# First full version of a raw Bass kernel for an RGCN layer and a sheaf layer: five engine programs, hand-placed semaphores, and one large SBUF buffer used for several purposes

A Trainium2 kernel in raw Bass, reviewed for correctness before it was run.

## The reference

~~~python
import numpy as np
import jax
import jax.numpy as jnp
def _softmax(x, axis=-1):
    return jax.nn.softmax(x, axis=axis)
def _gelu(x):
    return jax.nn.gelu(x, approximate=True)
def _silu(x):
    return jax.nn.silu(x)
def _sigmoid(x):
    return jax.nn.sigmoid(x)
def _layernorm(x, axis=-1, eps=1e-05):
    m = jnp.mean(x, axis=axis, keepdims=True)
    v = jnp.var(x, axis=axis, keepdims=True)
    return (x - m) / jnp.sqrt(v + eps)
def _scatter_add(tgt, idx, src, axis=0):
    return tgt.at[idx].add(src)
def _segment_sum(src, seg, n):
    return jax.ops.segment_sum(src, seg, n)
kernel_name = 'mk_gnn_resnorm_d2_gnn_r8_70e4b8'
def setup_inputs(seed: int=0):
    np.random.seed(seed)
    _w = jnp.asarray
    def _rec_inputs():
        import jax
        import jax.numpy as jnp
        _gk = jax.random.key(seed)
        x = 0.0004528 + 0.9998 * jax.random.normal(jax.random.fold_in(_gk, 1), (12500, 16), jnp.float32)
        src = jax.random.randint(jax.random.fold_in(_gk, 2), (400000,), 0, 12500, jnp.int32)
        dst = jax.random.randint(jax.random.fold_in(_gk, 3), (400000,), 0, 12500, jnp.int32)
        _o = jnp.argsort(dst, stable=True)
        src = src[_o]
        dst = dst[_o]
        edge_type_8 = jax.random.randint(jax.random.fold_in(_gk, 12), (400000,), 0, 8, jnp.int32)
        return (x, src, dst, edge_type_8)
    x, src, dst, edge_type_8 = _rec_inputs()
    def _L0_gnn_setup():
        import jax, jax.numpy as jnp
        import numpy as np
        NUM_ENTITIES = 12500
        NUM_RELATIONS = 8
        NUM_CLASSES = 16
        HIDDEN = 16
        NUM_EDGES = 400000
        def rgcn_conv(x, src, dst, edge_type, W, root, bias):
            num_nodes = x.shape[0]
            x_src = x[src]
            msg = jnp.zeros((src.shape[0], W.shape[2]), x.dtype)
            for r in range(NUM_RELATIONS):
                msg = msg + jnp.where((edge_type == r)[:, None], x_src @ W[r], jnp.zeros((), x.dtype))
            cnt = jnp.zeros((num_nodes, NUM_RELATIONS), x.dtype).at[dst, edge_type].add(1.0)
            norm = 1.0 / jnp.maximum(cnt[dst, edge_type], 1.0)
            agg = jax.ops.segment_sum(msg * norm[:, None], dst, num_segments=num_nodes)
            return agg + x @ root + bias
        key = jax.random.key(seed)
        ks = jax.random.split(key, 9)
        s = 1.0 / np.sqrt(HIDDEN)
        edge_index = jax.random.randint(ks[0], (2, NUM_EDGES), 0, NUM_ENTITIES, dtype=jnp.int32)
        edge_type = jax.random.randint(ks[1], (NUM_EDGES,), 0, NUM_RELATIONS, dtype=jnp.int32)
        return {'embed': jax.random.normal(ks[2], (NUM_ENTITIES, HIDDEN), jnp.float32), 'W1': jax.random.normal(ks[3], (NUM_RELATIONS, HIDDEN, HIDDEN), jnp.float32) * s, 'root1': jax.random.normal(ks[4], (HIDDEN, HIDDEN), jnp.float32) * s, 'b1': jnp.zeros((HIDDEN,), jnp.float32), 'W2': jax.random.normal(ks[5], (NUM_RELATIONS, HIDDEN, NUM_CLASSES), jnp.float32) * s, 'root2': jax.random.normal(ks[6], (HIDDEN, NUM_CLASSES), jnp.float32) * s, 'b2': jnp.zeros((NUM_CLASSES,), jnp.float32), 'edge_index': edge_index, 'edge_type': edge_type}
    _L0_gnn_all = _L0_gnn_setup()
    _L0_gnn_in = {k: v for k, v in _L0_gnn_all.items() if k in ('W1', 'root1', 'b1', 'W2', 'root2', 'b2')}
    del _L0_gnn_all
    def _L1_gnn_setup():
        import jax, jax.numpy as jnp
        import numpy as np
        STALK_DIM = 16
        N_NODES = 6250
        N_EDGES = 50000
        HIDDEN = 64
        key = jax.random.key(seed)
        k1, k2, k3, k4 = jax.random.split(key, 4)
        d = STALK_DIM
        x = jax.random.normal(k1, (N_NODES, d), dtype=jnp.float32)
        edge_index = jax.random.randint(k2, (2, N_EDGES), 0, N_NODES, dtype=jnp.int64)
        W1 = jax.random.normal(k3, (HIDDEN, 2 * d), dtype=jnp.float32) * (1.0 / np.sqrt(2 * d))
        b1 = jnp.zeros((HIDDEN,), dtype=jnp.float32)
        W2 = jax.random.normal(k4, (d, HIDDEN), dtype=jnp.float32) * (1.0 / np.sqrt(HIDDEN))
        b2 = jnp.zeros((d,), dtype=jnp.float32)
        return {'x': x, 'edge_index': edge_index, 'W1': W1, 'b1': b1, 'W2': W2, 'b2': b2}
    _L1_gnn_all = _L1_gnn_setup()
    _L1_gnn_in = {k: v for k, v in _L1_gnn_all.items() if k in ('W1', 'b1', 'W2', 'b2')}
    del _L1_gnn_all
    return {'x': x, 'src': src, 'dst': dst, 'edge_type_8': edge_type_8, 'L0_gnn_W1': _L0_gnn_in['W1'], 'L0_gnn_root1': _L0_gnn_in['root1'], 'L0_gnn_b1': _L0_gnn_in['b1'], 'L0_gnn_W2': _L0_gnn_in['W2'], 'L0_gnn_root2': _L0_gnn_in['root2'], 'L0_gnn_b2': _L0_gnn_in['b2'], 'L1_gnn_W1': _L1_gnn_in['W1'], 'L1_gnn_b1': _L1_gnn_in['b1'], 'L1_gnn_W2': _L1_gnn_in['W2'], 'L1_gnn_b2': _L1_gnn_in['b2']}
def reference(x, src, dst, edge_type_8, L0_gnn_W1, L0_gnn_root1, L0_gnn_b1, L0_gnn_W2, L0_gnn_root2, L0_gnn_b2, L1_gnn_W1, L1_gnn_b1, L1_gnn_W2, L1_gnn_b2):
    import jax
    import jax.numpy as jnp
    def _L0_gnn_ref(embed, W1, root1, b1, W2, root2, b2, edge_index, edge_type):
        import jax, jax.numpy as jnp
        import numpy as np
        NUM_ENTITIES = 12500
        NUM_RELATIONS = 8
        NUM_CLASSES = 16
        HIDDEN = 16
        NUM_EDGES = 400000
        def rgcn_conv(x, src, dst, edge_type, W, root, bias):
            num_nodes = x.shape[0]
            x_src = x[src]
            msg = jnp.zeros((src.shape[0], W.shape[2]), x.dtype)
            for r in range(NUM_RELATIONS):
                msg = msg + jnp.where((edge_type == r)[:, None], x_src @ W[r], jnp.zeros((), x.dtype))
            cnt = jnp.zeros((num_nodes, NUM_RELATIONS), x.dtype).at[dst, edge_type].add(1.0)
            norm = 1.0 / jnp.maximum(cnt[dst, edge_type], 1.0)
            agg = jax.ops.segment_sum(msg * norm[:, None], dst, num_segments=num_nodes)
            return agg + x @ root + bias
        src, dst = (edge_index[0], edge_index[1])
        h = rgcn_conv(embed, src, dst, edge_type, W1, root1, b1)
        h = jax.nn.relu(h)
        h = rgcn_conv(h, src, dst, edge_type, W2, root2, b2)
        return jax.nn.log_softmax(h, axis=1)
    def _L1_gnn_ref(x, edge_index, W1, b1, W2, b2):
        import jax, jax.numpy as jnp
        import numpy as np
        STALK_DIM = 16
        N_NODES = 6250
        N_EDGES = 50000
        HIDDEN = 64
        d = x.shape[1]
        n = x.shape[0]
        src, dst = (edge_index[0], edge_index[1])
        xs, xd = (x[src], x[dst])
        def reflection(a, b):
            h = jax.nn.relu(jnp.concatenate([a, b], axis=1) @ W1.T + b1)
            return h @ W2.T + b2
        def householder(v):
            vn = v / jnp.maximum(jnp.linalg.norm(v, axis=1, keepdims=True), 1e-12)
            return jnp.eye(d, dtype=v.dtype)[None] - 2.0 * vn[:, :, None] * vn[:, None, :]
        F_s = householder(reflection(xs, xd))
        F_d = householder(reflection(xd, xs))
        L_sd = -jnp.einsum('eki,ekj->eij', F_s, F_d)
        ones_e = jnp.ones(src.shape[0], dtype=x.dtype)
        deg = jnp.zeros(n, dtype=x.dtype).at[src].add(ones_e).at[dst].add(ones_e)
        deg_inv_sqrt = 1.0 / jnp.sqrt(jnp.maximum(deg, 1e-05))
        coef = deg_inv_sqrt[src] * deg_inv_sqrt[dst]
        msg_s = coef[:, None] * jnp.einsum('eij,ej->ei', L_sd, xd)
        msg_d = coef[:, None] * jnp.einsum('eji,ej->ei', L_sd, xs)
        out = x - jnp.zeros_like(x).at[src].add(msg_s) - jnp.zeros_like(x).at[dst].add(msg_d)
        return jax.nn.relu(out)
    edge_index = jnp.stack([src, dst])
    x = _layernorm(x + _L0_gnn_ref(x, L0_gnn_W1, L0_gnn_root1, L0_gnn_b1, L0_gnn_W2, L0_gnn_root2, L0_gnn_b2, edge_index, edge_type_8), axis=-1)
    x = _layernorm(x + _L1_gnn_ref(x, edge_index, L1_gnn_W1, L1_gnn_b1, L1_gnn_W2, L1_gnn_b2), axis=-1)
    return x
_drawn_inputs = setup_inputs
def setup_inputs(seed=0):
    import zlib
    import numpy as np
    out = dict(_drawn_inputs(seed))
    spreads = {'L0_gnn_b1': (0.0, 0.1),
     'L0_gnn_b2': (0.0, 0.1),
     'L1_gnn_b1': (0.0, 0.713),
     'L1_gnn_b2': (0.0, 0.363)}
    factors = {}
    for name, (base, spread) in spreads.items():
        noise = np.random.default_rng([zlib.crc32(name.encode()), seed]).standard_normal(out[name].shape)
        drawn = base * np.exp(spread * noise) if base else spread * noise
        out[name] = jnp.asarray(drawn.astype(out[name].dtype))
    for name, factor in factors.items():
        out[name] = (out[name] * factor).astype(out[name].dtype)
    return out
~~~

## The kernel

A first version; none has passed the check yet.

The kernel computes two relational graph convolutions, a log-softmax residual with layer norm, then a sheaf diffusion layer with a second residual norm. Edges are sorted by `dst`, so each group of 3200 edges is reduced by one-hot matmuls into a 128-node window whose base is read from `first_i`; a flag chooses a slower all-windows path if a group does not fit. Sums over `src` go through de-duplicated accumulating scatters into five DRAM tables that are added at the end. `big` holds the relation counts first, the sheaf scratch next and the five returned tables last, so that everything fits in SBUF.

~~~python
import numpy as np
import concourse.bass as bass
from concourse import mybir
from contextlib import ExitStack
P = 128
N, D, R, E = 12500, 16, 8, 400000
TG = 25
GE = P * TG
NG = E // GE
UNITS = [(0, 13), (13, 25)]
UMAX = 13
W = 128
NB = -(-N // P)
NP = NB * P
NW = NP // W
NACC = NP + W
CB = 7
CN = CB * P
NC = NB // CB
HID = 64
ROW = D + 1
NT = 5
TROWS = NP + P
CHUNKS = [[(0, 4), (4, 8), (8, 12), (12, 13)], [(0, 4), (4, 8), (8, 12)]]
NCH = sum(len(c) for c in CHUNKS)
PER_TABLE = [[len(range(k, b - a, NT)) for k in range(NT)] for a, b in UNITS]
T_GROUP = [sum(p[k] for p in PER_TABLE) for k in range(NT)]
assert GE * NG == E and NC * CB == NB
class Chain:
    def __init__(self, eng, sem):
        self.eng, self.sem, self.n = eng, sem, 0
    def do(self, ins):
        ins.then_inc(self.sem, 1)
        self.n += 1
    def wait(self):
        self.eng.wait_ge(self.sem, self.n)
    def restart(self):
        if self.n:
            self.wait()
            self.eng.sem_clear(self.sem)
            self.n = 0
def build(nc, x, src, dst, et, l0w1, l0r1, l0b1, l0w2, l0r2, l0b2, l1w1, l1b1, l1w2, l1b2, out):
    f32, i32, bf16 = mybir.dt.float32, mybir.dt.int32, mybir.dt.bfloat16
    ALU, ACT = mybir.AluOpType, mybir.ActivationFunctionType
    AX = mybir.AxisListType.X
    RMAX = bass.bass_isa.ReduceOp.max
    ctx = ExitStack()
    with ctx:
        def sb(name, shape, dt=f32):
            return ctx.enter_context(nc.sbuf_tensor(name, shape, dt))
        def sem(name):
            return ctx.enter_context(nc.semaphore(name))
        h_table = nc.dram_tensor("h_table", [NP, D], f32).ap()
        x1_table = nc.dram_tensor("x1_table", [NP, ROW], f32).ap()
        sums = [nc.dram_tensor(f"sums{k}", [TROWS, D], f32).ap() for k in range(NT)]
        src_i = sb("src_i", [P, NG, TG], i32)
        dst_i = sb("dst_i", [P, NG, TG], i32)
        typ_i = sb("typ_i", [P, NG, TG], i32)
        agg = sb("agg", [P, NACC])
        big = sb("big", [P, NACC])
        cnt = big[0:R, :]
        ident = sb("ident", [P, P])
        iota_w = sb("iota_w", [P, P])
        iota_r = sb("iota_r", [P, R])
        before = sb("before", [P, P])
        expand = sb("expand", [R, P])
        band = sb("band", [R, P])
        ones = sb("ones", [P, P])
        dump = sb("dump", [P, 1])
        first_i = sb("first_i", [1, NG], i32)
        first_f = sb("first_f", [1, NG])
        base_tab = sb("base_tab", [P, NG + NW])
        wrel = [sb(f"wrel{k}", [P, D]) for k in range(2)]
        root = [sb(f"root{k}", [ROW, D]) for k in range(2)]
        w_hid = sb("w_hid", [2 * ROW, 2 * HID])
        b_hid = sb("b_hid", [2 * HID, 1])
        w_out = sb("w_out", [2 * HID, 2 * D])
        b_out = sb("b_out", [P, 2 * D])
        x_node = sb("x_node", [P, NB, D])
        h_node = sb("h_node", [P, NB, D])
        deg = sb("deg", [P, NB])
        stat = [sb(f"stat{k}", [P, NB]) for k in range(2)]
        cnt_c = sb("cnt_c", [R, CN])
        inv_c = sb("inv_c", [R, CN])
        agg_c = sb("agg_c", [P, CN])
        xs_c = sb("xs_c", [P, CB, D])
        xT_c = sb("xT_c", [ROW, CN])
        idx_s = [sb(f"idx_s{u}", [P, UMAX], i32) for u in range(2)]
        idx_d = [sb(f"idx_d{u}", [P, UMAX], i32) for u in range(2)]
        xx = [sb(f"xx{u}", [P, UMAX, 2 * ROW]) for u in range(2)]
        rel = sb("rel", [P, UMAX])
        dst_hot = sb("dst_hot", [P, UMAX, W])
        typ_hot = sb("typ_hot", [P, UMAX, R])
        typ_x = sb("typ_x", [P, UMAX, R, D])
        same = sb("same", [P, UMAX, P])
        same_b = sb("same_b", [P, UMAX, P])
        lo_hot = sb("lo_hot", [P, UMAX, P], bf16)
        hi_hot = sb("hi_hot", [P, UMAX, NB], bf16)
        lo_i = sb("lo_i", [P, UMAX], i32)
        hi_i = sb("hi_i", [P, UMAX], i32)
        red = sb("red", [P, 2])
        red_all = sb("red_all", [P, 2])
        flag_f = sb("flag_f", [1, 2])
        flag_i = sb("flag_i", [1, 1], i32)
        place = [0]
        def carve(*shape):
            size = int(np.prod(shape))
            v = big[:, place[0]:place[0] + size]
            place[0] += size
            names = "abc"[:len(shape)]
            if len(shape) == 1:
                return v
            return v.rearrange(f"p ({' '.join(names)}) -> p {' '.join(names)}", **dict(zip(names, shape)))
        vv = carve(UMAX, 2, D)
        xw = carve(UMAX, 2, D)
        m1 = carve(UMAX, 2, D)
        m2 = carve(UMAX, 2, D)
        m3 = carve(UMAX, D)
        msg = [carve(UMAX, 2, D) for _ in range(2)]
        n2 = carve(UMAX, 2)
        cc = carve(UMAX, 2)
        pv = carve(UMAX, 2)
        rv = carve(UMAX, 2)
        av = carve(UMAX, 2)
        bv = carve(UMAX, 2)
        qv = carve(UMAX)
        srcf = carve(UMAX)
        nbef = carve(UMAX)
        fidx = carve(UMAX)
        xT = [carve(4 * P) for _ in range(2)]
        hid = [carve(4 * P) for _ in range(2)]
        msum = [carve(UMAX, D) for _ in range(2)]
        idx_o = [carve(UMAX).bitcast(i32) for _ in range(2)]
        assert place[0] <= NACC
        tab = [big[:, k * NB * D:(k + 1) * NB * D] for k in range(NT)]
        z_node = x_node
        bank = [ctx.enter_context(nc.psum_tensor(f"bank{k}", [P, 512], f32)) for k in range(8)]
        ps_acc, ps_cnt, ps_hist = bank[0], bank[1], bank[2]
        ps_E = [bank[3], bank[4]]
        ps_xT = [bank[5], bank[6]]
        ps_o = bank[7]
        ps_t = [bank[1], bank[2]]
        ps_h = [bank[3], bank[4]]
        ps_v, ps_r, ps_s = bank[5], bank[6], bank[7]
        s_consts = sem("s_consts")
        s_iota = sem("s_iota")
        s_zeroed = sem("s_zeroed")
        s_loaded = sem("s_loaded")
        s_first = sem("s_first")
        s_row = sem("s_row")
        s_red = sem("s_red")
        s_redall = sem("s_redall")
        s_flag = sem("s_flag")
        s_tick = sem("s_tick")
        s_xfree = [sem(f"s_xfree{u}") for u in range(2)]
        s_idx = sem("s_idx")
        s_gat = [sem(f"s_gat{u}") for u in range(2)]
        s_gatc = [sem(f"s_gatc{u}") for u in range(2)]
        s_hot = sem("s_hot")
        s_acc = sem("s_acc")
        s_hhot = sem("s_hhot")
        s_hist = sem("s_hist")
        s_inv = sem("s_inv")
        s_E = sem("s_E")
        s_aggc = sem("s_aggc")
        s_xsc = sem("s_xsc")
        s_xTp = sem("s_xTp")
        s_xTc = sem("s_xTc")
        s_node = sem("s_node")
        s_hnode = sem("s_hnode")
        s_htab = sem("s_htab")
        s_ztab = sem("s_ztab")
        s_table = [sem(f"s_table{k}") for k in range(NT)]
        s_exp = sem("s_exp")
        s_act = sem("s_act")
        s_tr = sem("s_tr")
        s_xt = sem("s_xt")
        s_hp = sem("s_hp")
        s_hs = sem("s_hs")
        s_vd = sem("s_vd")
        s_vfree = sem("s_vfree")
        s_rr = sem("s_rr")
        s_rused = sem("s_rused")
        s_same = sem("s_same")
        s_msg = sem("s_msg")
        s_sp = sem("s_sp")
        s_ms = sem("s_ms")
        s_idxo = sem("s_idxo")
        s_scat = [sem(f"s_scat{u}") for u in range(2)]
        s_end = sem("s_end")
        s_sums = sem("s_sums")
        s_out = sem("s_out")
        s_vch = sem("s_vch")
        NLOAD = 24
        block = ctx.enter_context(nc.Block())
        groups = "(g p j) -> p g j"
        def blocks(ap):
            return ap.rearrange("(b p) d -> p b d", p=P)
        @block.sync
        def _(sp):
            def load(o, i):
                sp.dma_start(o, i, allow_slow_non_contiguous=True).then_inc(s_loaded, 16)
                loads.append(1)
            loads = []
            sp.dma_start(first_i[0:1, :], dst.rearrange("(o g e) -> o g e", o=1, e=GE)[:, :, 0],
                         allow_slow_non_contiguous=True).then_inc(s_first, 16)
            load(dst_i[:, :, :], dst.rearrange(groups, p=P, j=TG))
            load(src_i[:, :, :], src.rearrange(groups, p=P, j=TG))
            load(typ_i[:, :, :], et.rearrange(groups, p=P, j=TG))
            sp.wait_ge(s_zeroed, 1)
            load(x_node[:, 0:NB - 1, :], blocks(x[0:(NB - 1) * P, :]))
            load(x_node[0:N - (NB - 1) * P, NB - 1, :], x[(NB - 1) * P:N, :])
            for k, (w, r, b) in enumerate(((l0w1, l0r1, l0b1), (l0w2, l0r2, l0b2))):
                load(wrel[k][:, :], w.rearrange("r d f -> (r d) f"))
                load(root[k][0:D, :], r)
                load(root[k][D:ROW, :], b.rearrange("(o f) -> o f", o=1))
            w1T = l1w1.rearrange("h k -> k h")
            for half, (a, b) in enumerate(((0, ROW), (ROW, 0))):
                load(w_hid[a:a + D, half * HID:(half + 1) * HID], w1T[0:D, :])
                load(w_hid[b:b + D, half * HID:(half + 1) * HID], w1T[D:2 * D, :])
                load(b_hid[half * HID:(half + 1) * HID, :], l1b1.rearrange("(h o) -> h o", o=1))
                load(w_out[half * HID:(half + 1) * HID, half * D:(half + 1) * D], l1w2.rearrange("d h -> h d"))
                load(b_out[:, half * D:(half + 1) * D], l1b2.partition_broadcast(P))
            for k in range(NT):
                load(sums[k].rearrange("(p f) d -> p (f d)", p=P), agg[:, 0:TROWS * D // P])
            assert len(loads) == NLOAD + 2, len(loads)
            sp.wait_ge(s_hnode, NC)
            sp.dma_start(blocks(h_table), h_node[:, :, :]).then_inc(s_htab, 16)
            sp.wait_ge(s_ztab, 1)
            sp.dma_start(blocks(x1_table)[:, :, 0:D], x_node[:, :, :]).then_inc(s_htab, 16)
            sp.dma_start(blocks(x1_table)[:, :, D], deg[:, :], allow_slow_non_contiguous=True).then_inc(s_htab, 16)
            sp.wait_ge(s_end, 1)
            for k in range(NT):
                sp.dma_start(tab[k].rearrange("p (b d) -> p b d", d=D), blocks(sums[k][0:NP, :])).then_inc(s_sums, 16)
            sp.wait_ge(s_out, 1)
            sp.dma_start(blocks(out[0:(NB - 1) * P, :]), x_node[:, 0:NB - 1, :]).then_inc(s_out, 16)
            sp.dma_start(out[(NB - 1) * P:N, :], x_node[0:N - (NB - 1) * P, NB - 1, :]).then_inc(s_out, 16)
            sp.wait_ge(s_out, 33)
        LOADED = 16 * (NLOAD + 2)
        @block.gpsimd
        def _(pool):
            iota = nc.gpsimd.iota
            iota(ident[:, :], [[1, P]], base=0, channel_multiplier=-1,
                 allow_small_or_imprecise_dtypes=True).then_inc(s_iota, 1)
            iota(iota_w[:, :], [[1, P]], base=0, channel_multiplier=0,
                 allow_small_or_imprecise_dtypes=True).then_inc(s_iota, 1)
            iota(iota_r[:, :], [[1, R]], base=0, channel_multiplier=0,
                 allow_small_or_imprecise_dtypes=True).then_inc(s_iota, 1)
            iota(band[:, :], [[1, P]], base=0, channel_multiplier=-D,
                 allow_small_or_imprecise_dtypes=True).then_inc(s_iota, 1)
            iota(dump[:, :], [[0, 1]], base=NP, channel_multiplier=1,
                 allow_small_or_imprecise_dtypes=True).then_inc(s_iota, 1)
            iota(base_tab[:, NG:NG + NW], [[W, NW]], base=0, channel_multiplier=0,
                 allow_small_or_imprecise_dtypes=True).then_inc(s_iota, 1)
            pool.wait_ge(s_red, 1)
            nc.gpsimd.partition_all_reduce(red_all[:, :], red[:, :], P, RMAX).then_inc(s_redall, 1)
            pool.wait_ge(s_loaded, LOADED)
            def gather(to, table, idx):
                return pool.indirect_dma_start(out=to, out_offset=None, in_=table,
                                               in_offset=bass.IndirectOffsetOnAxis(ap=idx, axis=0))
            for k, table in enumerate((x, h_table)):
                if k:
                    pool.wait_ge(s_htab, 16)
                with pool.Fori(0, NG) as g:
                    for u, (a, b) in enumerate(UNITS):
                        pool.wait_ge(s_xfree[u], g + (k * NG + 1))
                        pool.sem_inc(s_tick, 1)
                        nc.gpsimd.tensor_copy(idx_s[u][:, 0:b - a], src_i[:, g, a:b]).then_inc(s_idx, 1)
                        pool.wait_ge(s_idx, 2 * g + (2 * k * NG + u + 1))
                        pool.sem_inc(s_tick, 1)
                        for j in range(b - a):
                            gather(xx[u][:, j, 0:D], table, idx_s[u][:, j:j + 1]).then_inc(s_gat[u], 16)
            pool.wait_ge(s_htab, 48)
            def gather_unit(u, g):
                a, b = UNITS[u]
                pool.wait_ge(s_xfree[u], g + (2 * NG + 1))
                pool.sem_inc(s_tick, 1)
                nc.gpsimd.tensor_copy(idx_s[u][:, 0:b - a], src_i[:, g, a:b]).then_inc(s_idx, 1)
                nc.gpsimd.tensor_copy(idx_d[u][:, 0:b - a], dst_i[:, g, a:b]).then_inc(s_idx, 1)
                pool.wait_ge(s_idx, 4 * g + (4 * NG + 2 * u + 2))
                pool.sem_inc(s_tick, 1)
                for j in range(b - a):
                    gather(xx[u][:, j, 0:ROW], x1_table, idx_s[u][:, j:j + 1]).then_inc(s_gatc[u], 16)
                    gather(xx[u][:, j, ROW:2 * ROW], x1_table, idx_d[u][:, j:j + 1]).then_inc(s_gatc[u], 16)
            def scatter_unit(u, g):
                a, b = UNITS[u]
                pool.wait_ge(s_ms, 2 * g + (u + 2))
                pool.sem_inc(s_tick, 1)
                pool.wait_ge(s_idxo, 2 * g + (u + 1))
                pool.sem_inc(s_tick, 1)
                for j in range(b - a):
                    k = j % NT
                    if j >= NT:
                        done = (PER_TABLE[0][k] if u else 0) + j // NT
                        pool.wait_ge(s_table[k], 16 * T_GROUP[k] * g + 16 * done)
                        pool.sem_inc(s_tick, 1)
                    pool.indirect_dma_start(out=sums[k], out_offset=bass.IndirectOffsetOnAxis(ap=idx_o[u][:, j:j + 1], axis=0),
                                            in_=msum[u][:, j, :], in_offset=None, compute_op=ALU.add).then_inc(s_table[k], 16)
            def scattered(u, g):
                for k in range(NT):
                    done = PER_TABLE[0][k] + (PER_TABLE[1][k] if u else 0)
                    pool.wait_ge(s_table[k], 16 * T_GROUP[k] * g + 16 * done)
                pool.sem_inc(s_scat[u], 1)
            for u in range(2):
                gather_unit(u, 0)
            with pool.Fori(0, NG - 1) as g:
                for u in range(2):
                    scatter_unit(u, g)
                    gather_unit(u, g + 1)
                    scattered(u, g)
            for u in range(2):
                scatter_unit(u, NG - 1)
                scattered(u, NG - 1)
            pool.sem_inc(s_end, 1)
        @block.vector
        def _(dve):
            V = nc.vector
            ch = Chain(dve, s_vch)
            for t in (agg, big, x_node, w_hid, w_out, xT_c, ones, deg):
                ch.do(V.memset(t[:], 1.0 if t in (ones, xT_c) else 0.0))
            ch.wait()
            V.tensor_scalar(flag_f[0:1, :], ones[0:1, 0:2], 1.0, None, ALU.mult).then_inc(s_zeroed, 1)
            dve.wait_ge(s_iota, 6)
            ch.do(V.tensor_scalar(before[:, :], ident[:, :], 0.0, None, ALU.is_lt))
            ch.do(V.tensor_scalar(expand[:, :], band[:, :], 0.0, None, ALU.is_ge))
            ch.do(V.tensor_scalar(band[:, :], band[:, :], float(D), None, ALU.is_lt))
            dve.wait_ge(s_first, 16)
            ch.do(V.tensor_copy(first_f[0:1, :], first_i[0:1, :]))
            ch.wait()
            ch.do(V.tensor_tensor(expand[:, :], expand[:, :], band[:, :], ALU.mult))
            ch.do(V.tensor_scalar(ident[:, :], ident[:, :], 0.0, None, ALU.is_equal))
            ch.wait()
            for s in (s_xfree[0], s_xfree[1], s_node, s_vd, s_vfree, s_rused, s_ms, s_scat[0], s_scat[1]):
                V.tensor_scalar(stat[0][:, 0:1], ones[:, 0:1], 1.0, None, ALU.mult).then_inc(s, 1)
            V.tensor_scalar(stat[0][:, 0:1], ones[:, 0:1], 1.0, None, ALU.mult).then_inc(s_consts, 1)
            dve.wait_ge(s_row, 1)
            ch.do(V.tensor_copy(base_tab[:, 0:NG], ps_acc[:, 0:NG]))
            dve.wait_ge(s_loaded, LOADED)
            ch.wait()
            off = typ_x[:, :, :, :].rearrange("p a b c -> p (a b c)")
            part = NG // 5 * TG
            for h in range(5):
                gs = slice(h * NG // 5, (h + 1) * NG // 5)
                o = off[:, 0:part].rearrange("p (g j) -> p g j", j=TG)
                ch.do(V.tensor_tensor(o, dst_i[:, gs, :], base_tab[:, gs].unsqueeze(2).to_broadcast([P, NG // 5, TG]),
                                      ALU.subtract))
                ch.wait()
                ch.do(V.tensor_reduce(stat[0][:, h:h + 1], off[:, 0:part], AX, ALU.max))
                ch.do(V.tensor_reduce(stat[1][:, h:h + 1], off[:, 0:part], AX, ALU.min, negate=True))
            ch.wait()
            ch.do(V.tensor_reduce(red[:, 0:1], stat[0][:, 0:5], AX, ALU.max))
            V.tensor_reduce(red[:, 1:2], stat[1][:, 0:5], AX, ALU.max).then_inc(s_red, 1)
            dve.wait_ge(s_redall, 1)
            ch.do(V.tensor_scalar(flag_f[0:1, 0:1], red_all[0:1, 0:1], float(W - 1), None, ALU.is_le))
            ch.do(V.tensor_scalar(flag_f[0:1, 1:2], red_all[0:1, 1:2], 0.0, None, ALU.is_le))
            ch.wait()
            V.tensor_tensor(flag_i[0:1, :], flag_f[0:1, 0:1], flag_f[0:1, 1:2], ALU.mult).then_inc(s_flag, 1)
            ch.restart()
            dve.wait_ge(s_flag, 1)
            def add_window(u, g, windows, phase, rows):
                a, b = UNITS[u]
                n = b - a
                def step(column, base, count):
                    ch.do(V.tensor_scalar(rel[:, 0:n], dst_i[:, g, a:b], base_tab[:, bass.ds(column, 1)], None,
                                          ALU.subtract))
                    ch.wait()
                    V.tensor_tensor(dst_hot[:, 0:n, :], rel[:, 0:n].unsqueeze(2).to_broadcast([P, n, W]),
                                    iota_w[:, :].unsqueeze(1).to_broadcast([P, n, W]), ALU.is_equal).then_inc(s_hot, 1)
                    dve.wait_ge(s_acc, count + 1)
                    acc = agg[0:rows, bass.ds(base, W)]
                    ch.do(V.tensor_tensor(acc, acc, ps_acc[0:rows, 0:W], ALU.add))
                    if phase == 0:
                        acc = cnt[:, bass.ds(base, W)]
                        ch.do(V.tensor_tensor(acc, acc, ps_cnt[0:R, 0:W], ALU.add))
                if windows == 1:
                    base = dve.value_load(first_i[0:1, bass.ds(g, 1)], min_val=0, max_val=N - 1)
                    step(g, base, 2 * g + (2 * phase * NG + u))
                else:
                    ch.restart()
                    with dve.Fori(0, NW) as w:
                        step(w + NG, w * W, g * (2 * NW) + w + (2 * phase * NG + u) * NW)
                        ch.restart()
            def relational(phase, windows):
                with dve.Fori(0, NG) as g:
                    for u, (a, b) in enumerate(UNITS):
                        n = b - a
                        ch.do(V.tensor_tensor(typ_hot[:, 0:n, :], typ_i[:, g, a:b].unsqueeze(2).to_broadcast([P, n, R]),
                                              iota_r[:, :].unsqueeze(1).to_broadcast([P, n, R]), ALU.is_equal))
                        ch.wait()
                        dve.wait_ge(s_gat[u], g * (16 * n) + 16 * n * (phase * NG + 1))
                        V.tensor_tensor(typ_x[:, 0:n, :, :],
                                        typ_hot[:, 0:n, :].unsqueeze(3).to_broadcast([P, n, R, D]),
                                        xx[u][:, 0:n, 0:D].unsqueeze(2).to_broadcast([P, n, R, D]),
                                        ALU.mult).then_inc(s_xfree[u], 1)
                        if phase == 1:
                            ch.do(V.tensor_scalar(lo_i[:, 0:n], src_i[:, g, a:b], P - 1, None, ALU.bitwise_and))
                            ch.do(V.tensor_scalar(hi_i[:, 0:n], src_i[:, g, a:b], 7, None, ALU.logical_shift_right))
                            ch.wait()
                            ch.do(V.tensor_tensor(lo_hot[:, 0:n, :], lo_i[:, 0:n].unsqueeze(2).to_broadcast([P, n, P]),
                                                  iota_w[:, :].unsqueeze(1).to_broadcast([P, n, P]), ALU.is_equal))
                            V.tensor_tensor(hi_hot[:, 0:n, :], hi_i[:, 0:n].unsqueeze(2).to_broadcast([P, n, NB]),
                                            iota_w[:, 0:NB].unsqueeze(1).to_broadcast([P, n, NB]),
                                            ALU.is_equal).then_inc(s_hhot, 1)
                        add_window(u, g, windows, phase, P)
                        if phase == 1:
                            dve.wait_ge(s_hist, 2 * g + (u + 1))
                            ch.do(V.tensor_tensor(deg[:, :], deg[:, :], ps_hist[:, 0:NB], ALU.add))
                    ch.restart()
            def nodes(phase):
                with dve.Fori(0, NC) as i:
                    ch.do(V.tensor_copy(cnt_c[:, :], cnt[:, bass.ds(i * CN, CN)]))
                    ch.do(V.tensor_scalar(inv_c[:, :], cnt[:, bass.ds(i * CN, CN)], 1.0, None, ALU.max))
                    ch.wait()
                    V.reciprocal(inv_c[:, :], inv_c[:, :]).then_inc(s_inv, 1)
                    dve.wait_ge(s_E, i + (phase * NC + 1))
                    half = CN // 2
                    for h in range(2):
                        last = V.tensor_tensor(agg_c[:, h * half:(h + 1) * half], agg[:, bass.ds(i * CN + h * half, half)],
                                               ps_E[h][:, 0:half], ALU.mult)
                        if h == 0:
                            ch.do(last)
                    last.then_inc(s_aggc, 1)
                    dve.wait_ge(s_node, i + (phase * NC + 2))
                    res = ps_o[:, 0:CB * D].rearrange("p (b d) -> p b d", d=D)
                    o = h_node[:, bass.ds(i * CB, CB), :]
                    if phase == 0:
                        d = deg[:, bass.ds(i * CB, CB)]
                        ch.do(V.tensor_tensor(d, d, ps_o[:, CB * D:CB * D + CB], ALU.add))
                        V.tensor_scalar(o, res, 0.0, None, ALU.max).then_inc(s_hnode, 1)
                    else:
                        ch.do(V.tensor_copy(o, res))
                    ch.restart()
            full = [P, NB, D]
            def wide(s):
                return s[:, :].unsqueeze(2).to_broadcast(full)
            def layer_norm(y, tmp, act_count, extra=None):
                ch.wait()
                ch.do(V.tensor_reduce(stat[0][:, :], y, AX, ALU.add))
                ch.wait()
                ch.do(V.tensor_scalar(stat[0][:, :], stat[0][:, :], 1.0 / D, None, ALU.mult))
                ch.wait()
                ch.do(V.tensor_tensor(y, y, wide(stat[0]), ALU.subtract))
                ch.wait()
                ch.do(V.tensor_tensor(tmp, y, y, ALU.mult))
                ch.wait()
                ch.do(V.tensor_reduce(stat[1][:, :], tmp, AX, ALU.add))
                ch.wait()
                V.tensor_scalar(stat[1][:, :], stat[1][:, :], 1.0 / D, 1e-5, ALU.mult, ALU.add).then_inc(s_exp, 1)
                dve.wait_ge(s_act, act_count)
                ch.do(V.reciprocal(stat[1][:, :], stat[1][:, :]))
                ch.wait()
            def program(windows):
                relational(0, windows)
                nodes(0)
                dve.wait_ge(s_htab, 16)
                ch.do(V.memset(agg[:, :], 0.0))
                ch.restart()
                relational(1, windows)
                nodes(1)
                z, y = h_node[:, :, :], x_node[:, :, :]
                tmp = agg[:, 0:NB * D].rearrange("p (b d) -> p b d", d=D)
                ch.do(V.tensor_reduce(stat[0][:, :], z, AX, ALU.max))
                ch.wait()
                ch.do(V.tensor_tensor(z, z, wide(stat[0]), ALU.subtract))
                ch.wait()
                V.tensor_scalar(deg[:, :], deg[:, :], 1e-5, None, ALU.max).then_inc(s_exp, 1)
                dve.wait_ge(s_act, 2)
                ch.do(V.tensor_reduce(stat[0][:, :], tmp, AX, ALU.add))
                ch.do(V.reciprocal(deg[:, :], deg[:, :]))
                ch.wait()
                ch.do(V.tensor_tensor(y, y, z, ALU.add))
                ch.wait()
                V.tensor_scalar(stat[1][:, :], stat[0][:, :], 1.0, None, ALU.mult).then_inc(s_exp, 1)
                dve.wait_ge(s_act, 3)
                ch.do(V.tensor_tensor(y, y, wide(stat[1]), ALU.subtract))
                layer_norm(y, tmp, 4)
                V.tensor_tensor(y, y, wide(stat[1]), ALU.mult).then_inc(s_ztab, 1)
                dve.wait_ge(s_ztab, 1)
                ch.do(V.memset(agg[0:D, :], 0.0))
                ch.restart()
                with dve.Fori(0, NG) as g:
                    done = 0
                    for u, (a, b) in enumerate(UNITS):
                        sheaf_unit(u, a, b - a, g, done, windows)
                        done += len(CHUNKS[u])
                    ch.restart()
                dve.wait_ge(s_sums, 16 * NT)
                for k in range(1, NT):
                    ch.do(V.tensor_tensor(tab[0], tab[0], tab[k], ALU.add))
                    ch.wait()
                ch.restart()
                with dve.Fori(0, NC) as i:
                    V.tensor_copy(agg_c[0:D, :], agg[0:D, bass.ds(i * CN, CN)]).then_inc(s_aggc, 1)
                    dve.wait_ge(s_node, i + (2 * NC + 2))
                    ch.do(V.tensor_copy(h_node[:, bass.ds(i * CB, CB), :],
                                        ps_o[:, 0:CB * D].rearrange("p (b d) -> p b d", d=D)))
                    ch.restart()
                ch.do(V.tensor_tensor(z, z, tab[0].rearrange("p (b d) -> p b d", d=D), ALU.add))
                ch.wait()
                ch.do(V.tensor_tensor(z, z, wide(deg), ALU.mult))
                ch.wait()
                ch.do(V.tensor_tensor(z, z, y, ALU.add))
                ch.wait()
                ch.do(V.tensor_scalar(z, z, 0.0, None, ALU.max))
                ch.wait()
                ch.do(V.tensor_tensor(y, y, z, ALU.add))
                layer_norm(y, tmp, 5)
                V.tensor_tensor(y, y, wide(stat[1]), ALU.mult).then_inc(s_out, 1)
            def sheaf_unit(u, a, n, g, done, windows):
                ch.do(V.tensor_copy(srcf[:, 0:n], src_i[:, g, a:a + n]))
                ch.wait()
                V.tensor_copy(fidx[:, 0:n], srcf[:, 0:n]).then_inc(s_same, 1)
                for c, (ca, cb) in enumerate(CHUNKS[u]):
                    m = cb - ca
                    dve.wait_ge(s_rr, NCH * g + (done + c + 1))
                    V.tensor_tensor(same[:, ca:cb, :], srcf[:, ca:cb].unsqueeze(2).to_broadcast([P, m, P]),
                                    ps_r[:, 0:m * P].rearrange("p (a e) -> p a e", e=P), ALU.is_equal).then_inc(s_rused, 1)
                dve.wait_ge(s_rused, NCH * g + (done + len(CHUNKS[u]) + 1))
                ch.do(V.tensor_tensor(same_b[:, 0:n, :], same[:, 0:n, :],
                                      before[:, :].unsqueeze(1).to_broadcast([P, n, P]), ALU.mult))
                ch.wait()
                ch.do(V.tensor_reduce(nbef[:, 0:n], same_b[:, 0:n, :], AX, ALU.add))
                ch.do(V.tensor_scalar(fidx[:, 0:n], srcf[:, 0:n], dump[:, 0:1], None, ALU.subtract))
                ch.wait()
                ch.do(V.tensor_scalar(nbef[:, 0:n], nbef[:, 0:n], 0.0, None, ALU.is_equal))
                ch.wait()
                ch.do(V.tensor_tensor(fidx[:, 0:n], fidx[:, 0:n], nbef[:, 0:n], ALU.mult))
                ch.wait()
                dve.wait_ge(s_scat[u], g + 1)
                V.tensor_scalar(idx_o[u][:, 0:n], fidx[:, 0:n], dump[:, 0:1], None, ALU.add).then_inc(s_idxo, 1)
                dve.wait_ge(s_vd, NCH * g + (done + len(CHUNKS[u]) + 1))
                v, xu, mu = vv[:, 0:n], xw[:, 0:n], msg[u][:, 0:n]
                t1, t2, t3 = m1[:, 0:n], m2[:, 0:n], m3[:, 0:n]
                both = [P, n, 2, D]
                xs = xx[u][:, 0:n, :].rearrange("p n (s r) -> p n s r", s=2)
                V.tensor_tensor(v.rearrange("p n s d -> p n (s d)"),
                                ps_v[:, 0:n * 2 * D].rearrange("p (n d) -> p n d", d=2 * D),
                                b_out[:, :].unsqueeze(1).to_broadcast([P, n, 2 * D]), ALU.add).then_inc(s_vfree, 1)
                dve.wait_ge(s_gatc[u], g * (32 * n) + 32 * n)
                V.tensor_tensor(xu, xs[:, :, :, 0:D], xs[:, :, :, D:ROW].to_broadcast(both), ALU.mult).then_inc(s_xfree[u], 1)
                dve.wait_ge(s_vfree, 2 * g + (u + 2))
                ch.do(V.tensor_tensor(t1, v, v, ALU.mult))
                dve.wait_ge(s_xfree[u], g + (2 * NG + 2))
                ch.do(V.tensor_tensor(t2, v, xu, ALU.mult))
                ch.do(V.tensor_tensor(t3, v[:, :, 0, :], v[:, :, 1, :], ALU.mult))
                ch.wait()
                ch.do(V.tensor_reduce(n2[:, 0:n], t1, AX, ALU.add))
                ch.do(V.tensor_reduce(pv[:, 0:n], t2, AX, ALU.add))
                ch.do(V.tensor_reduce(qv[:, 0:n], t3, AX, ALU.add))
                ch.wait()
                for s in range(2):
                    ch.do(V.tensor_tensor(t1[:, :, s, :], v[:, :, s, :], xu[:, :, 1 - s, :], ALU.mult))
                ch.do(V.tensor_scalar(cc[:, 0:n], n2[:, 0:n], 1e-24, 0.5, ALU.max, ALU.mult))
                ch.wait()
                ch.do(V.tensor_reduce(rv[:, 0:n], t1, AX, ALU.add))
                ch.do(V.reciprocal(cc[:, 0:n], cc[:, 0:n]))
                ch.wait()
                ch.do(V.tensor_tensor(av[:, 0:n], cc[:, 0:n], pv[:, 0:n], ALU.mult))
                ch.wait()
                for s in range(2):
                    ch.do(V.tensor_tensor(bv[:, 0:n, s], av[:, 0:n, 1 - s], qv[:, 0:n], ALU.mult))
                ch.do(V.tensor_tensor(t2, v, av[:, 0:n].unsqueeze(3).to_broadcast(both), ALU.mult))
                ch.wait()
                ch.do(V.tensor_tensor(bv[:, 0:n], rv[:, 0:n], bv[:, 0:n], ALU.subtract))
                ch.wait()
                ch.do(V.tensor_tensor(bv[:, 0:n], bv[:, 0:n], cc[:, 0:n], ALU.mult))
                for s in range(2):
                    ch.do(V.tensor_tensor(mu[:, :, s, :], xu[:, :, 1 - s, :], t2[:, :, 1 - s, :], ALU.subtract))
                ch.wait()
                ch.do(V.tensor_tensor(t1, v, bv[:, 0:n].unsqueeze(3).to_broadcast(both), ALU.mult))
                ch.wait()
                V.tensor_tensor(mu, mu, t1, ALU.subtract).then_inc(s_msg, 1)
                add_window(u, g, windows, 2, D)
            fast = dve.value_load(flag_i[0:1, 0:1], min_val=0, max_val=1)
            with dve.If(fast == 1):
                program(1)
            with dve.Else():
                program(NW)
        @block.scalar
        def _(act):
            A = nc.scalar
            for phase in range(2):
                node = (x_node, h_node)[phase]
                act.wait_ge(s_loaded, LOADED)
                if phase == 1:
                    act.wait_ge(s_hnode, NC)
                with act.Fori(0, NC) as i:
                    A.copy(xs_c[:, :, :], node[:, bass.ds(i * CB, CB), :]).then_inc(s_xsc, 1)
                    act.wait_ge(s_xTp, i + (phase * NC + 1))
                    act.sem_inc(s_tick, 1)
                    act.wait_ge(s_node, i + (phase * NC + 1))
                    A.copy(xT_c[0:D, 0:4 * P], ps_xT[0][0:D, :])
                    A.copy(xT_c[0:D, 4 * P:CN], ps_xT[1][0:D, 0:CN - 4 * P]).then_inc(s_xTc, 1)
            tmp = agg[:, 0:NB * D].rearrange("p (b d) -> p b d", d=D)
            act.wait_ge(s_exp, 1)
            A.activation(tmp, h_node[:, :, :], ACT.Exp).then_inc(s_act, 1)
            A.activation(deg[:, :], deg[:, :], ACT.Sqrt).then_inc(s_act, 1)
            act.wait_ge(s_exp, 2)
            A.activation(stat[1][:, :], stat[1][:, :], ACT.Ln).then_inc(s_act, 1)
            act.wait_ge(s_exp, 3)
            A.activation(stat[1][:, :], stat[1][:, :], ACT.Sqrt).then_inc(s_act, 1)
            with act.Fori(0, NG) as g:
                done = 0
                for u, (a, b) in enumerate(UNITS):
                    nch = len(CHUNKS[u])
                    for s in range(nch + 1):
                        if s < nch:
                            m = (CHUNKS[u][s][1] - CHUNKS[u][s][0]) * P
                            act.wait_ge(s_tr, NCH * g + (done + s + 1))
                            A.copy(xT[s % 2][0:2 * ROW, 0:m], ps_t[s % 2][0:2 * ROW, 0:m]).then_inc(s_xt, 1)
                        if s > 0:
                            c = s - 1
                            m = (CHUNKS[u][c][1] - CHUNKS[u][c][0]) * P
                            act.wait_ge(s_hp, NCH * g + (done + c + 1))
                            act.sem_inc(s_tick, 1)
                            act.wait_ge(s_vd, NCH * g + (done + max(c - 1, 0) + 1))
                            A.activation(hid[c % 2][:, 0:m], ps_h[c % 2][:, 0:m], ACT.Relu,
                                         bias=b_hid[:, 0:1]).then_inc(s_hs, 1)
                    act.wait_ge(s_scat[u], g + 1)
                    act.sem_inc(s_tick, 1)
                    act.wait_ge(s_sp, 2 * g + (u + 1))
                    A.copy(msum[u][:, 0:b - a, :],
                           ps_s[:, 0:(b - a) * D].rearrange("p (n d) -> p n d", d=D)).then_inc(s_ms, 1)
                    done += nch
            act.wait_ge(s_exp, 4)
            A.activation(stat[1][:, :], stat[1][:, :], ACT.Sqrt).then_inc(s_act, 1)
        @block.tensor
        def _(pe):
            mm = nc.tensor.matmul
            pe.wait_ge(s_consts, 1)
            mm(ps_acc[:, 0:NG], ones[0:1, :], first_f[0:1, :], start=True, stop=True).then_inc(s_row, 1)
            pe.wait_ge(s_flag, 1)
            pe.wait_ge(s_loaded, LOADED)
            def windows_of(u, g, windows, phase, work):
                if windows == 1:
                    pe.wait_ge(s_hot, 2 * g + (2 * phase * NG + u + 1))
                    pe.sem_inc(s_tick, 1)
                    work()
                else:
                    with pe.Fori(0, NW) as w:
                        pe.wait_ge(s_hot, g * (2 * NW) + w + ((2 * phase * NG + u) * NW + 1))
                        pe.sem_inc(s_tick, 1)
                        work()
            def relational(phase, windows):
                with pe.Fori(0, NG) as g:
                    for u, (a, b) in enumerate(UNITS):
                        n = b - a
                        if phase == 1:
                            pe.wait_ge(s_hhot, 2 * g + (u + 1))
                            pe.sem_inc(s_tick, 1)
                            for j in range(n):
                                last = mm(ps_hist[:, 0:NB], lo_hot[:, j, :], hi_hot[:, j, :], start=j == 0, stop=j == n - 1)
                            last.then_inc(s_hist, 1)
                        def work():
                            if phase == 0:
                                for j in range(n):
                                    mm(ps_cnt[0:R, 0:W], typ_hot[:, j, :], dst_hot[:, j, :], start=j == 0, stop=j == n - 1)
                            for j in range(n):
                                last = mm(ps_acc[:, 0:W], typ_x[:, j, :, :].rearrange("p r d -> p (r d)"),
                                          dst_hot[:, j, :], start=j == 0, stop=j == n - 1)
                            last.then_inc(s_acc, 1)
                        windows_of(u, g, windows, phase, work)
            def nodes(phase):
                with pe.Fori(0, NC) as i:
                    pe.wait_ge(s_xsc, i + (phase * NC + 1))
                    pe.sem_inc(s_tick, 1)
                    for b in range(CB):
                        last = nc.tensor.transpose(ps_xT[b // 4][0:D, (b % 4) * P:(b % 4 + 1) * P], xs_c[:, b, :], ident[:, :])
                    last.then_inc(s_xTp, 1)
                    pe.wait_ge(s_inv, i + (phase * NC + 1))
                    pe.sem_inc(s_tick, 1)
                    for h in range(2):
                        last = mm(ps_E[h][:, 0:CN // 2], expand[:, :], inv_c[:, h * CN // 2:(h + 1) * CN // 2],
                                  start=True, stop=True)
                    last.then_inc(s_E, 1)
                    pe.wait_ge(s_aggc, i + (phase * NC + 1))
                    pe.sem_inc(s_tick, 1)
                    pe.wait_ge(s_xTc, i + (phase * NC + 1))
                    pe.sem_inc(s_tick, 1)
                    for b in range(CB):
                        o = ps_o[:, b * D:(b + 1) * D]
                        mm(o, agg_c[:, b * P:(b + 1) * P], wrel[phase][:, :], start=True, stop=False)
                        last = mm(o, xT_c[:, b * P:(b + 1) * P], root[phase][:, :], start=False, stop=True)
                        if phase == 0:
                            last = mm(ps_o[:, CB * D + b:CB * D + b + 1], cnt_c[:, b * P:(b + 1) * P], ones[0:R, 0:1],
                                      start=True, stop=True)
                    last.then_inc(s_node, 1)
            def sheaf(windows):
                with pe.Fori(0, NG) as g:
                    done = 0
                    for u, (a, b) in enumerate(UNITS):
                        n, nch = b - a, len(CHUNKS[u])
                        pe.wait_ge(s_same, 2 * g + (u + 1))
                        pe.sem_inc(s_tick, 1)
                        for c, (ca, cb) in enumerate(CHUNKS[u]):
                            pe.wait_ge(s_rused, NCH * g + (done + c + 1))
                            pe.sem_inc(s_tick, 1)
                            for j in range(ca, cb):
                                last = mm(ps_r[:, (j - ca) * P:(j - ca + 1) * P], srcf[:, j:j + 1].to_broadcast([P, P]),
                                          ident[:, :], start=True, stop=True)
                            last.then_inc(s_rr, 1)
                        pe.wait_ge(s_gatc[u], g * (32 * n) + 32 * n)
                        pe.sem_inc(s_tick, 1)
                        for s in range(nch + 2):
                            if s < nch:
                                ca, cb = CHUNKS[u][s]
                                for j in range(ca, cb):
                                    last = nc.tensor.transpose(ps_t[s % 2][0:2 * ROW, (j - ca) * P:(j - ca + 1) * P],
                                                               xx[u][:, j, :], ident[:, :])
                                last.then_inc(s_tr, 1)
                            if 0 < s <= nch:
                                c = s - 1
                                m = (CHUNKS[u][c][1] - CHUNKS[u][c][0]) * P
                                pe.wait_ge(s_xt, NCH * g + (done + c + 1))
                                pe.sem_inc(s_tick, 1)
                                mm(ps_h[c % 2][:, 0:m], w_hid[:, :], xT[c % 2][0:2 * ROW, 0:m],
                                   start=True, stop=True).then_inc(s_hp, 1)
                            if s > 1:
                                c = s - 2
                                ca, cb = CHUNKS[u][c]
                                pe.wait_ge(s_hs, NCH * g + (done + c + 1))
                                pe.sem_inc(s_tick, 1)
                                if c == 0:
                                    pe.wait_ge(s_vfree, 2 * g + (u + 1))
                                    pe.sem_inc(s_tick, 1)
                                for j in range(ca, cb):
                                    last = mm(ps_v[:, j * 2 * D:(j + 1) * 2 * D], hid[c % 2][:, (j - ca) * P:(j - ca + 1) * P],
                                              w_out[:, :], start=True, stop=True)
                                last.then_inc(s_vd, 1)
                        pe.wait_ge(s_msg, 2 * g + (u + 1))
                        pe.sem_inc(s_tick, 1)
                        pe.wait_ge(s_ms, 2 * g + (u + 1))
                        pe.sem_inc(s_tick, 1)
                        for j in range(n):
                            last = mm(ps_s[:, j * D:(j + 1) * D], same[:, j, :], msg[u][:, j, 0, :], start=True, stop=True)
                        last.then_inc(s_sp, 1)
                        def work():
                            for j in range(n):
                                last = mm(ps_acc[0:D, 0:W], msg[u][:, j, 1, :], dst_hot[:, j, :], start=j == 0, stop=j == n - 1)
                            last.then_inc(s_acc, 1)
                        windows_of(u, g, windows, 2, work)
                        done += nch
            def program(windows):
                relational(0, windows)
                nodes(0)
                relational(1, windows)
                nodes(1)
                sheaf(windows)
                with pe.Fori(0, NC) as i:
                    pe.wait_ge(s_aggc, i + (2 * NC + 1))
                    pe.sem_inc(s_tick, 1)
                    for b in range(CB):
                        last = nc.tensor.transpose(ps_o[:, b * D:(b + 1) * D], agg_c[0:D, b * P:(b + 1) * P], ident[0:D, 0:D])
                    last.then_inc(s_node, 1)
            fast = pe.value_load(flag_i[0:1, 0:1], min_val=0, max_val=1)
            with pe.If(fast == 1):
                program(1)
            with pe.Else():
                program(NW)
_INS = ['x', 'src', 'dst', 'edge_type_8', 'L0_gnn_W1', 'L0_gnn_root1', 'L0_gnn_b1', 'L0_gnn_W2', 'L0_gnn_root2', 'L0_gnn_b2', 'L1_gnn_W1', 'L1_gnn_b1', 'L1_gnn_W2', 'L1_gnn_b2']
def kernel(**inputs):
    import numpy as _np
    import concourse.bacc as _bacc
    from concourse import mybir as _mybir
    from concourse.bass_utils import run_bass_kernel_spmd as _run
    nc = _bacc.Bacc("TRN2", target_bir_lowering=False, num_devices=1)
    arrays, args = {}, []
    for name in _INS:
        a = _np.ascontiguousarray(inputs[name])
        arrays[f"in_{name}"] = a
        args.append(nc.dram_tensor(f"in_{name}", a.shape, _mybir.dt.from_np(a.dtype), kind="ExternalInput").ap())
    args.append(nc.dram_tensor("out", (12500, 16), _mybir.dt.float32, kind="ExternalOutput").ap())
    build(nc, *args)
    r = _run(nc, [arrays], core_ids=[0])
    return r.results[0]["out"]
~~~

## The check

The check is the build for the chip, then a run in the instruction-level simulator with its race detector on. The run must end, and the outputs must be finite and agree with the reference within bounds. The ways it can end:

A. it passes
B. a data race: two accesses to the same memory (SBUF, PSUM or DRAM) that nothing orders, a PSUM bank conflict among them
C. a semaphore race: a wait that different increments can meet, or an increment or clear that is not ordered with a wait and can change what the wait sees
D. deadlock or hang: instructions wait on each other for ever, whether the build finds the cycle, the simulator stops, or the run times out
E. NaN or inf turns up in an output or on the way
F. wrong values: finite, but they differ from the reference by more than the check allows
G. a read of memory that was never written or still holds another tile's data, or an access out of bounds
H. the build refuses the kernel: no space, an operand or instruction that the hardware rules do not allow, or a check of the builder such as low-precision accumulation
I. the chip stops the program with an error

## The review, before the run

**Space.** The SBUF tensors add up to about 210,250 bytes per partition. The Trainium skill's SBUF page gives about 208 KiB (212,992) usable, so they fit narrowly. All eight PSUM banks are taken, and the widest use is 512 fp32. `carve` uses about 5,400 of 12,672 columns.

**Counts found safe.**
- The `load` calls number 26, matching `LOADED`.
- `s_gat[u]` grows 16n per trip and is waited with `16 * n * (phase * NG + 1)`. `s_gatc` grows 32n.
- `s_idx` stands at 4·NG on entering the sheaf, as `gather_unit` expects.
- `s_hot` and `s_acc` stand at 2·phase·NG at each phase start.
- `s_node`, `s_vd`, `s_rused`, `s_ms`, `s_scat`, `s_vfree` and `s_xfree` each start at 1, and their waits include it.
- `s_table` uses `T_GROUP` = [6,6,5,4,4], with one scatter in flight per table.
- `s_act` reaches 5, and `s_out` reaches 33.

**Reuse found safe.**
- From one unit to the next, `typ_x`, `typ_hot`, `dst_hot`, `same` and `msg` are rewritten only after DVE has waited on `s_acc`.
- `xx[u]` is freed by `s_xfree`, which DVE raises after waiting for all of the unit's `s_vd`, so PE's transposes are done.
- The `xT`, `hid`, `ps_t` and `ps_h` ping-pong holds over both units. For example, ACT's `max(c - 1, 0) + 1` covers chunk c-2.
- `ps_o` and `ps_s` share bank 7, but the final transposes follow `s_sums`, which follows ACT's last read.
- `msum` and `idx_o` wait on `s_scat`.
- The PE/ACT/Pool waits form no cycle.

**Values.** The Householder algebra matches the reference, and the signs cancel correctly. Degree is the `dst` count from `cnt` plus the `src` histogram. Scatter indices are unique within a column, because duplicates go to row NP+p. A group spans about 100 nodes with a deviation near 2, so `fast` is 1. `first_i` + 128 stays inside `NACC`. Zeroed padding keeps everything finite.

**Slow path.** `program(1)` leaves `ch.n` nonzero, and the Else branch is traced with that stale count. It would wait for increments that never come, but these inputs do not take it.

**Least trusted: the change of owner of `big` at the end.** SP does `sp.wait_ge(s_end, 1)` and then writes `tab[k]`. `tab[1]` is columns 1568–3135 of `big`. Adding up `carve`, `msg[1]` is columns 2288–2703, inside `tab[1]`.

The last reader of `msg[1]` is PE, in group 124, unit 1. It first does the `ps_s` matmuls on `msg[u][:, j, 0, :]` with `last.then_inc(s_sp, 1)`. It then waits on `s_hot` and runs `mm(ps_acc[0:D, 0:W], msg[u][:, j, 1, :], dst_hot[:, j, :], ...)`, raising `s_acc`.

Traced backwards, `s_end` comes from Pool after `scattered(1, NG - 1)`. That needs the scatters, which need `s_ms` and `s_idxo`. `s_ms` needs ACT's copy, which needs `s_sp`. `s_idxo` was raised by DVE before `s_msg`.

No link in this chain passes through the last `s_hot` or `s_acc`. Only DVE waits for that `s_acc`, and DVE then goes straight to `dve.wait_ge(s_sums, 16 * NT)` without telling SP. Earlier groups are covered because DVE's next unit follows `s_acc`; the last unit has no successor.

So SP's DMA write of `tab[1]` and PE's read of `msg[1]` have no ordering. In time, three rounds of scatters probably let PE finish first, so values would likely come out right. A detector that follows semaphores should still report it.

**Smaller doubts.** The initial credits write `stat[0][:, 0:1]` ten times on DVE without waits, and the range check overwrites `off` after reads without a wait; an in-order engine should allow both. `base_tab[:, bass.ds(column, 1)]` is a pointer scalar at a register offset, which the builder might refuse. `s_out` mixes a compute increment with DMA increments, though the totals add up.

Chances: A 17%, B 58%, C 5%, D 4%, E 1%, F 4%, G 2%, H 8%, I 1%.

Forecast: B.

## The result

The version failed with a data race.

~~~text
RaceCondition: Single-core race (core 0)
WRITE(stat0) without proper synchronization with prior op WRITE(stat0) which is DVE instruction #16, but this WRITE is only synchronized with DVE instructions through #15.
Prior Instruction I-1006 : DVE TensorScalarPtr wait:S[s_vch]>=14 out=[dt.float32@stat0_set:[[98, 128], [1, 1]]] in=[dt.float32@ones_set:[[128, 128], [1, 1]], 1] op0=AluOpType.mult reverse0=False op1=AluOpType.bypass reverse1=False apply_transpose=False is_tensor_scalar_addr=False is_scalar_tensor_tensor=False is_tensor_tensor_scan=False negate_second_output=False  update:S[s_xfree0]++1
Current Instruction I-1007 : DVE TensorScalarPtr out=[dt.float32@stat0_set:[[98, 128], [1, 1]]] in=[dt.float32@ones_set:[[128, 128], [1, 1]], 1] op0=AluOpType.mult reverse0=False op1=AluOpType.bypass reverse1=False apply_transpose=False is_tensor_scalar_addr=False is_scalar_tensor_tensor=False is_tensor_tensor_scan=False negate_second_output=False  update:S[s_xfree1]++1
~~~

## The repair

A later version passed the same check. Against the failing version:

~~~diff
--- before.py
+++ after.py
@@ -188,6 +188,7 @@
         s_idxo = sem("s_idxo")
         s_scat = [sem(f"s_scat{u}") for u in range(2)]
         s_end = sem("s_end")
+        s_free = sem("s_free")
         s_sums = sem("s_sums")
         s_out = sem("s_out")
         s_vch = sem("s_vch")
@@ -230,6 +231,7 @@
             sp.dma_start(blocks(x1_table)[:, :, 0:D], x_node[:, :, :]).then_inc(s_htab, 16)
             sp.dma_start(blocks(x1_table)[:, :, D], deg[:, :], allow_slow_non_contiguous=True).then_inc(s_htab, 16)
             sp.wait_ge(s_end, 1)
+            sp.wait_ge(s_free, 1)
             for k in range(NT):
                 sp.dma_start(tab[k].rearrange("p (b d) -> p b d", d=D), blocks(sums[k][0:NP, :])).then_inc(s_sums, 16)
             sp.wait_ge(s_out, 1)
@@ -319,7 +321,7 @@
             for t in (agg, big, x_node, w_hid, w_out, xT_c, ones, deg):
                 ch.do(V.memset(t[:], 1.0 if t in (ones, xT_c) else 0.0))
             ch.wait()
-            V.tensor_scalar(flag_f[0:1, :], ones[0:1, 0:2], 1.0, None, ALU.mult).then_inc(s_zeroed, 1)
+            dve.sem_inc(s_zeroed, 1)
             dve.wait_ge(s_iota, 6)
             ch.do(V.tensor_scalar(before[:, :], ident[:, :], 0.0, None, ALU.is_lt))
             ch.do(V.tensor_scalar(expand[:, :], band[:, :], 0.0, None, ALU.is_ge))
@@ -331,8 +333,8 @@
             ch.do(V.tensor_scalar(ident[:, :], ident[:, :], 0.0, None, ALU.is_equal))
             ch.wait()
             for s in (s_xfree[0], s_xfree[1], s_node, s_vd, s_vfree, s_rused, s_ms, s_scat[0], s_scat[1]):
-                V.tensor_scalar(stat[0][:, 0:1], ones[:, 0:1], 1.0, None, ALU.mult).then_inc(s, 1)
-            V.tensor_scalar(stat[0][:, 0:1], ones[:, 0:1], 1.0, None, ALU.mult).then_inc(s_consts, 1)
+                dve.sem_inc(s, 1)
+            dve.sem_inc(s_consts, 1)
             dve.wait_ge(s_row, 1)
             ch.do(V.tensor_copy(base_tab[:, 0:NG], ps_acc[:, 0:NG]))
             dve.wait_ge(s_loaded, LOADED)
@@ -347,7 +349,7 @@
                 ch.wait()
                 ch.do(V.tensor_reduce(stat[0][:, h:h + 1], off[:, 0:part], AX, ALU.max))
                 ch.do(V.tensor_reduce(stat[1][:, h:h + 1], off[:, 0:part], AX, ALU.min, negate=True))
-            ch.wait()
+                ch.wait()
             ch.do(V.tensor_reduce(red[:, 0:1], stat[0][:, 0:5], AX, ALU.max))
             V.tensor_reduce(red[:, 1:2], stat[1][:, 0:5], AX, ALU.max).then_inc(s_red, 1)
             dve.wait_ge(s_redall, 1)
@@ -484,6 +486,7 @@
                         sheaf_unit(u, a, b - a, g, done, windows)
                         done += len(CHUNKS[u])
                     ch.restart()
+                dve.sem_inc(s_free, 1)
                 dve.wait_ge(s_sums, 16 * NT)
                 for k in range(1, NT):
                     ch.do(V.tensor_tensor(tab[0], tab[0], tab[k], ALU.add))
~~~

## Which parts matter

Each of these was run through the same check:

- the repair without its part at lines 322 to 322 (from `V.tensor_scalar(flag_f[0:1, :], ones[0:1, 0:2], 1.0, None, ALU.mult).t`) of the failing version: passed the check
- only the part of the repair at lines 334 to 335 (from `V.tensor_scalar(stat[0][:, 0:1], ones[:, 0:1], 1.0, None, ALU.mult).th`) of the failing version: failed with a data race ("RaceCondition: Single-core race (core 0) / WRITE(typ_x) without proper synchronization with prior op READ(typ_x) which is DVE instruction #19, but this WRITE is only synchronized with DVE instructions through #17. / Prior Instruction I-1023 : DVE TensorReduce out=[dt.float32@stat1_set:[[98, 128], [1, 1]]] in=[dt.float32@typ_x_set:[[1664, 128], [1, 625]]] op=AluOpType.min axis=AxisListType.X negate=True  update:S[s_vch]++1")
- the repair without its part at lines 233 to 233 (from `for k in range(NT):`) of the failing version: failed with a data race ("RaceCondition: Single-core race (core 0) / WRITE(big) without proper synchronization with prior op READ(big) which is PE instruction #29732, but this WRITE is only synchronized with PE instructions through #29731. The current op is SDMA packets on HWDGE queue of SP (qSPDynamicHW) engines 0,1,2,3,4,5,6,7,8,9,10,11,12,13,14,15 (#31 on engine 0). / Prior Instruction I-2990 :  PE Matmult out=[dt.float32@bank0_set:[[512, 16], [1, 128]]] in=[dt.float32@dst_hot_set:[[1664, 128], [1, 128]], dt.float32@big_set+2304:[[12672, 128], [1, 16]]] start_tensor_calc=True ")
- the repair without its part at lines 350 to 350 (from `ch.wait()`) of the failing version: failed with a data race ("RaceCondition: Single-core race (core 0) / WRITE(typ_x) without proper synchronization with prior op READ(typ_x) which is DVE instruction #18, but this WRITE is only synchronized with DVE instructions through #16. / Prior Instruction I-1024 : DVE TensorReduce out=[dt.float32@stat1_set:[[98, 128], [1, 1]]] in=[dt.float32@typ_x_set:[[1664, 128], [1, 625]]] op=AluOpType.min axis=AxisListType.X negate=True  update:S[s_vch]++1")
- the repair without its part at lines 487 to 487 (from `dve.wait_ge(s_sums, 16 * NT)`) of the failing version: deadlocked ("DeadlockException: Deadlock detected! / simulate(): machine quiescent with 10 timeline(s) still parked — deadlock: /   core 0 I-1628: parked on SemWait { wait: SyncWait { sync_type: semaphore, id: 155, ant_name: Some("s_sums"), wait_mode: sem_ge_imm, wait_value: Some(80), wait_reg: None }, receive_overhead_ns: 7 }")
- only the part of the repair at lines 191 to 191 (from `s_sums = sem("s_sums")`) of the failing version: failed with a data race, as before

## Why

**The reported fault.** The credit loop runs `V.tensor_scalar(stat[0][:, 0:1], ones[:, 0:1], 1.0, None, ALU.mult).then_inc(s, 1)` for nine semaphores, and once more for `s_consts`. That is ten writes of one column with no wait between them. The instructions exist only to carry increments, but each has a real output.

**Counting to the message.**
- DVE issues 8 memsets, `flag_f`, `before`, `expand`, `band`, the `first_f` copy, the `expand` product and the `ident` comparison. That makes 15 instructions.
- All but `flag_f` are chained, so the `ch.wait()` ahead of the loop is for 14. This is the printed `wait:S[s_vch]>=14`.
- The first credit, on `s_xfree0`, is instruction #16. The second, on `s_xfree1`, has no wait of its own, so it is ordered only through #15. It writes the same `stat0` column as #16.

Being on one in-order engine does not count as order for this detector between these two DVE writes.

**Two more races behind it.** The runs of parts show them.

1. In the range check, each trip writes `off` (`typ_x`), waits, and reduces it twice. The next trip then writes `off` again, because `ch.wait()` stands after the loop. With only the credit repair in place, `base_tab` is #16, the first subtraction #17 and the reductions #18 and #19. The wait after the subtraction covers #17. The second trip's write is therefore unordered with #19, as printed.

2. At the end, SP writes `tab[k]` over the sheaf scratch after `s_end` alone. `msg[1]` starts at column 2288 of `big`, so `msg[1][:, 0, 1, :]` starts at 2304, the printed `big_set+2304`. `tab[1]` covers columns 1568 to 3135. `s_end` reaches back through the scatters, `s_ms` and `s_sp` to the `ps_s` matmuls. It does not reach the `ps_acc` matmuls that follow them. The message matches: synchronized through #29731, read at #29732.

**What each part of the repair does.**
- Lines 334–335, `dve.sem_inc(s, 1)` and `dve.sem_inc(s_consts, 1)`, remove the ten writes. This is a cure. No memory is touched, and the `ch.wait()` just before still guarantees that `ident`, `expand`, `ones` and `first_f` are finished when the credits go out. With only this part the `stat0` report is gone and the `typ_x` one appears.
- Line 350, `ch.wait()` moved into the loop, makes each write of `off` wait for both reductions of the previous trip. Without it the `typ_x` race returns.
- `sp.wait_ge(s_free, 1)` orders the `tab` writes behind DVE's last `s_acc` wait. Without it the `big` race appears.
- `dve.sem_inc(s_free, 1)` stands after the sheaf loop and before DVE's wait on `s_sums`. Without it SP stops at its `s_free` wait, which precedes the five DMAs. DVE then parks on `s_sums` for 80, which those DMAs would have supplied. That is the printed deadlock.
- The declaration of `s_free` alone changes nothing.
- `dve.sem_inc(s_zeroed, 1)` has nothing to do with the failure: the repair without it passes. The old `flag_f` write stands alone after a wait.

**Not settled.** The repair without lines 334–335 was not run. No run shows whether any of the three races ever changed a value. The stale `ch.n` with which the slow branch is traced is unchanged by the repair, and no output printed above singles that branch out.

## On a chip

By the code, the reported `stat0` race should do no harm: all ten instructions write the same 1.0, and a later reduction overwrites the column before anything reads it. The `big` race could corrupt `msg[1]` if the DMA landed before PE's last matmuls; that rests on the code, and nothing shown says how likely it is. For the `typ_x` overwrite, the Trainium skill's VectorE page measures stale same-engine reads after writes without a semaphore, but not a write after a read, so harm there is open.

## The review in hindsight

The letter was right, and the place named as least trusted was a real race. The run without the `s_free` wait reports it at the very offset that the review's carve arithmetic implies. The deciding step was tracing `s_end` backwards and finding that "No link in this chain passes through the last `s_hot` or `s_acc`."

The race that failed first, however, was seen and dismissed: "The initial credits write `stat[0][:, 0:1]` ten times on DVE without waits, and the range check overwrites `off` after reads without a wait; an in-order engine should allow both." The assumption left unchecked was that program order on one engine orders its memory accesses for the check. Both places it excused were reported as races.

The code argued against that assumption. The `Chain` class exists to put waits between dependent instructions on the same engine. In `sheaf_unit`, for example, a `ch.wait()` stands between the reduction that reads `t1` and the instructions that rewrite it. A search for DVE writes to a reused buffer with no such wait would have found the credit loop and the range check before any run.

## What to carry to other kernels

In hand-synchronised code, treat two DVE instructions that touch the same bytes, at least one of them writing, as unordered until a semaphore wait that depends on the first one's completion, or an explicit drain, separates them; the runs above reported both write after write and write after read on DVE. A compute instruction issued only to raise a semaphore still has an output that can race, so after a wait or an explicit drain that covers all the work being announced a bare semaphore increment is cleaner; without such a wait or drain it does not signal that the work is complete. When a buffer changes owner, trace the handover signal back to every last reader, especially in the final trip, where no later iteration supplies the missing order. One race report does not mean one race: here two more stood behind the first.
